# A change to a kernel

A Trainium2 kernel in raw Bass for eight cores. Each change is traced through the code before it is run; then its result is given, and at the end why.

## The inputs

From the reference program:

~~~python
kernel_name = 'mk_adj_preln_d1_adj_r2_b5b278'
_drawn_inputs = setup_inputs
def setup_inputs(seed: int=0):
    np.random.seed(seed)
    _w = jnp.asarray
    def _rec_inputs():
        import jax
        import jax.numpy as jnp
        _gk = jax.random.key(seed)
        x = -0.0001538 + 1 * jax.random.normal(jax.random.fold_in(_gk, 1), (8, 1024, 384), jnp.float32)
        _a = jax.random.bernoulli(jax.random.fold_in(_gk, 2), 0.00195312, (8, 1024, 1024))
        _af = _a.astype(jnp.float32)
        _af = _af * jax.random.uniform(jax.random.fold_in(_gk, 3), (8, 1024, 1024), jnp.float32, 0.05, 0.999992)
        adj = _af
        return (x, adj)
    x, adj = _rec_inputs()
    def _L0_gnn_setup():
        import jax, jax.numpy as jnp
        import numpy as np
        B, N, D, H = (8, 512, 384, 12)
        HD = D // H
        def _split_heads(x):
            b, n, _ = x.shape
            return x.reshape(b, n, H, HD).transpose(0, 2, 1, 3)
        key = jax.random.key(seed)
        ks = jax.random.split(key, 10)
        input_graph = jax.random.normal(ks[0], (B, N, D), dtype=jnp.float32)
        u = jax.random.uniform(ks[1], (B, N, N), dtype=jnp.float32)
        keep = jax.random.uniform(ks[2], (B, N, N)) < 0.15
        adj = jnp.where(keep, u, 0.0)
        s = 1.0 / np.sqrt(D)
        Wq = jax.random.normal(ks[3], (D, D), dtype=jnp.float32) * s
        bq = jnp.zeros((D,), dtype=jnp.float32)
        Wk = jax.random.normal(ks[4], (D, D), dtype=jnp.float32) * s
        bk = jnp.zeros((D,), dtype=jnp.float32)
        Wv = jax.random.normal(ks[5], (D, D), dtype=jnp.float32) * s
        bv = jnp.zeros((D,), dtype=jnp.float32)
        beta = jnp.asarray(0.1, dtype=jnp.float32)
        return {'input_graph': input_graph, 'adj': adj, 'Wq': Wq, 'bq': bq, 'Wk': Wk, 'bk': bk, 'Wv': Wv, 'bv': bv, 'beta': beta}
    _L0_gnn_all = _L0_gnn_setup()
    _L0_gnn_in = {k: v for k, v in _L0_gnn_all.items() if k in ('Wq', 'bq', 'Wk', 'bk', 'Wv', 'bv', 'beta')}
    del _L0_gnn_all
    return {'x': x, 'adj': adj, 'L0_gnn_Wq': _L0_gnn_in['Wq'], 'L0_gnn_bq': _L0_gnn_in['bq'], 'L0_gnn_Wk': _L0_gnn_in['Wk'], 'L0_gnn_bk': _L0_gnn_in['bk'], 'L0_gnn_Wv': _L0_gnn_in['Wv'], 'L0_gnn_bv': _L0_gnn_in['bv'], 'L0_gnn_beta': _L0_gnn_in['beta']}
def setup_inputs(seed=0):
    import zlib
    import numpy as np
    out = dict(_drawn_inputs(seed))
    spreads = {'L0_gnn_bq': (0.0, 0.776), 'L0_gnn_bk': (0.0, 0.8), 'L0_gnn_bv': (0.0, 0.1)}
    factors = {}
    for name, (base, spread) in spreads.items():
        noise = np.random.default_rng([zlib.crc32(name.encode()), seed]).standard_normal(out[name].shape)
        drawn = base * np.exp(spread * noise) if base else spread * noise
        out[name] = jnp.asarray(drawn.astype(out[name].dtype))
    for name, factor in factors.items():
        out[name] = (out[name] * factor).astype(out[name].dtype)
    return out
~~~

## The kernel

This version passes the check below. Parts that the changes do not touch are left out, as marked.

~~~python
import math
from contextlib import ExitStack
import concourse.bass as bass
from concourse import mybir
B, N, D, H = 8, 1024, 384, 12
HD = D // H
P = 128
NT = N // P
KC = D // P
GH = P // HD
NG = H // GH
CW = 512
NHALF = N // CW
TPH = CW // P
EPS = 1e-5
SCALE = 1.0 / math.sqrt(HD)
MASKED = 9.0e15
BIG = 3.0e38
TERMS = ((0, 0), (1, 0), (0, 1))
SK = len(TERMS) * HD
PAIR = 2
PAIRS = NT // PAIR
S_SLOTS = 2
P_SLOTS = 4
T_SLOTS = 2 * GH
UNITS = H * NT
PAIR_UNITS = PAIR * H
GROUP_UNITS = PAIR * GH
GROUPS = UNITS // GROUP_UNITS
BLOCKS = 2 * KC * NHALF
K_BLOCKS = KC * NHALF
LAST_UNITS = UNITS - GROUP_UNITS
ROUND = 4
ROUNDS = UNITS // ROUND
WEIGH_FROM = 3
T_BANKS = 3
K0, K1, Q0, Q1 = range(4)
BLOCK_ORDER = ((K0, 0), (Q0, 0), (K0, 1), (Q0, 1), (K1, 0), (K1, 1), (K0, 2), (K1, 2), (Q0, 2),
               (Q1, 0), (Q1, 1), (Q1, 2))
FIRST_OF_HALF1 = BLOCK_ORDER.index((K1, 0))
TURN_DURING = BLOCK_ORDER.index((Q0, 1))
LOW_LAST = (0, 2, 1)
FIRST_TILES = 2
W_PIECES = ((0, 1), (1, KC))
ADD_FROM = (0, 1, 2, 4, 5, GROUPS - 1)
LATE_V = 2
EARLY_BLOCKS = BLOCKS - KC
STD_TILES = ((0, 2), (2, TPH), (TPH, NT))
WARM_UP = 12
WARM_AFTER = 2
X_TILES = ((0, 2), (2, TPH), (TPH, NT))
DMA = 16
STACKED = DMA * len(TERMS)
DVE_MASKS = 2
def piece(c):
    return 0 if c == 0 else 1
def unit(u):
    pair, r = divmod(u, PAIR_UNITS)
    h, s = divmod(r, PAIR)
    if u >= LAST_UNITS:
        s, j = divmod(u - LAST_UNITS, GH)
        h = H - GH + j
    return PAIR * pair + s, h, s
def turned_to(u):
    t, h, s = unit(u)
    return (t // PAIR * H + h) % T_SLOTS, s
def visit(q):
    w = q - WEIGH_FROM
    return divmod(w, 2) if 0 <= w < 2 * (GROUPS - 1) else None
def finished(q):
    n, half = divmod(q - WEIGH_FROM, 2)
    return n if half == 1 and 0 <= n < GROUPS - 1 else None
def turned_order():
    order = []
    def turn(u, half):
        if 0 <= u < UNITS:
            order.append((u, half))
# ... lines 78 to 94 left out
    banks, last, here = {}, {}, {}
# ... lines 96 to 100 left out
T_BANK, T_BEFORE = turned_order()
def gnn_layer_kernel(nc, x, adj, Wq, bq, Wk, bk, Wv, bv, beta, out):
    fp32, f32r = mybir.dt.float32, mybir.dt.float32r
    ALU, ACT = mybir.AluOpType, mybir.ActivationFunctionType
    x_t, out_t, adj_t_rows = (a.rearrange("(p t) d -> p t d", t=NT) for a in (x, out, adj))
    ctx = ExitStack()
    with ctx:
        def sb(name, shape, where=ctx):
            return where.enter_context(nc.sbuf_tensor(name, shape, fp32))
        def bank(name, banks=1):
            return ctx.enter_context(nc.psum_tensor(name, [P, banks, CW], fp32))
        def sem(name):
            return ctx.enter_context(nc.semaphore(name))
        ident = sb("ident", [P, P])
        b_k, nbq = (sb(n, [P, KC]) for n in ("b_k", "nbq"))
        b_rows = sb("b_rows", [2 * KC, P])
        b_v = sb("b_v", [P, D])
# ... lines 118 to 132 left out
        ks = sb("ks", [SK, H, N])
        with ExitStack() as early:
            w_raw = [sb(f"w_raw{i}", [P, KC, D], early) for i in range(3)]
        qs = sb("qs", [SK, H, CW])
        with ExitStack() as early:
            wk = sb("wk", [P, 2, KC, D], early)
            k_stage = [sb("k_stage0", [P, 2, N], early)]
            hT0 = sb("hT0", [P, 2, KC, TPH, P], early)
            wv = sb("wv", [P, 2, KC, D], early)
            k_stage += [sb("k_stage1", [P, 2, N], early)]
            sb("unused", [P, CW], early)
            hT1 = sb("hT1", [P, 2, KC, TPH, P], early)
            wq = sb("wq", [P, 2, KC, D], early)
            k_stage += [sb("k_stage2", [P, 2, N], early)]
        q_stage = xb[:].rearrange("p t d -> p (t d)").rearrange("p (c s n) -> p c s n", s=2, c=KC)
        with ExitStack() as units:
            prob = [sb(f"prob{i}", [P, N], units) for i in range(P_SLOTS)]
            pT = [sb(f"pT{i}", [P, NT, PAIR, P], units) for i in range(T_SLOTS)]
        pT = pT[:4] + pT[-1:] + pT[4:-1]
        def stage(s, c, part):
            return k_stage[c][:, part, CW * s:CW * (s + 1)] if s < Q0 else q_stage[:, c, part]
        def by_key(a):
            return a[:].rearrange("p (k t) -> p t k", t=NT)
        def by_tile(a):
            return a[:].rearrange("p (t k) -> p t k", t=NT)
        def h_half(part, i, half):
            return (hT0, hT1)[half][:, part, i]
        def h_tile(part, t):
            return (hT0, hT1)[t // TPH][:, part, :, t % TPH]
        ps_s = bank("ps_s", 2 * S_SLOTS)
        ps_t = [bank(f"ps_t{i}") for i in range(T_BANKS)]
        ps_o = bank("ps_o")
        ps_h = (*ps_t, ps_o)
        ps_v = (ps_o, ps_t[2])
        def kq_bank(m):
            return ps_s[:, m % 4] if m < EARLY_BLOCKS else ps_o[:, 0]
        x_ld = [sem(f"x_ld{i}") for i in range(len(X_TILES))]
# ... lines 170 to 183 left out
        wv_hi, wv_lo = sem("wv_hi"), sem("wv_lo")
        kq_mm = sem("kq_mm")
        kq_hi, kq_lo = sem("kq_hi"), sem("kq_lo")
        st_k = [[sem(f"st_k{c}{j}") for j in range(GH)] for c in range(KC)]
        st_q0 = [[sem(f"st_q0{c}{j}") for j in range(GH)] for c in range(KC)]
        st_q1 = [sem(f"st_q1{j}") for j in range(GH)]
        v_mm, v_ev = sem("v_mm"), sem("v_ev")
        v_copied, v_biased = sem("v_copied"), sem("v_biased")
# ... lines 192 to 211 left out
        block = ctx.enter_context(nc.Block())
        def stack_q0(queue, c, j):
            for g, (_, b) in enumerate(TERMS):
                queue.dma_start(qs[HD * g:HD * (g + 1), GH * c + j, :],
                                stage(Q0, c, b)[HD * j:HD * (j + 1)]).then_inc(st_q0[c][j], DMA)
        @block.sync
        def _(sp):
            def load_x(i):
                tiles = slice(*X_TILES[i])
                sp.dma_start(xb[:, tiles, :], x_t[:, tiles, :]).then_inc(x_ld[i], DMA)
            def load_w(i, src, ld):
                sp.dma_start(w_raw[i][:], src.rearrange("(p c) n -> p c n", c=KC)).then_inc(ld, DMA)
            load_x(0)
            load_x(1)
            load_w(0, Wk, wk_ld)
            load_w(1, Wq, wq_ld)
            for i, src in enumerate((bk, bq)):
                sp.dma_start(b_rows[KC * i:KC * (i + 1), :], src.rearrange("(c p) -> c p", p=P)).then_inc(b_ld, DMA)
            load_x(2)
            load_w(2, Wv, wv_ld)
            sp.dma_start(nbeta[:], beta.rearrange("(o n) -> o n", o=1).to_broadcast([P, 1])).then_inc(beta_ld, DMA)
            for t in range(DVE_MASKS):
                sp.dma_start(adj_early[t][:], adj_t_rows[:, t, :]).then_inc(adj_early_ld, DMA)
            sp.dma_start(b_v[:], bv.rearrange("(o n) -> o n", o=1).to_broadcast([P, D])).then_inc(bv_ld, DMA)
            def stack_k(c, j):
                for g, (a, _) in enumerate(TERMS):
                    sp.dma_start(ks[HD * g:HD * (g + 1), GH * c + j, :],
                                 k_stage[c][HD * j:HD * (j + 1), a]).then_inc(st_k[c][j], DMA)
            for c in range(KC):
                sp.wait_ge(kq_lo, BLOCK_ORDER.index((K1, c)) + 1)
                for j in range(GH):
                    stack_k(c, j)
            sp.wait_ge(kq_lo, BLOCK_ORDER.index((Q0, KC - 1)) + 1)
            for j in range(GH):
                stack_q0(sp, KC - 1, j)
            def stack_q1(j):
                for g, (_, b) in enumerate(TERMS):
                    sp.dma_start(qs[HD * g:HD * (g + 1), j::GH, :],
                                 q_stage[HD * j:HD * (j + 1), :, b]).then_inc(st_q1[j], DMA)
            def rows(a, pair):
                return a[:, PAIR * pair:PAIR * (pair + 1), :]
            for pair in range(PAIRS):
                if pair >= 1:
                    sp.wait_ge(out_st, DMA * pair)
                sp.dma_start(x_res[:], rows(x_t, pair)).then_inc(xr_ld, DMA)
                if pair == 1:
                    for j in range(GH):
                        sp.wait_ge(qk_done, PAIR_UNITS * pair + PAIR * (H - GH + j + 1))
                        if j == 0:
                            sp.wait_ge(kq_lo, BLOCKS)
                        stack_q1(j)
                if pair == PAIRS - 1:
                    sp.wait_ge(res_done, GROUPS - 1)
                    sp.dma_start(rows(out_t, pair)[:, :, 0:D - P], x_res[:, :, 0:D - P]).then_inc(out_st, DMA)
                    for s in range(PAIR):
                        sp.wait_ge(last_res_done, s + 1)
                        sp.dma_start(rows(out_t, pair)[:, s, D - P:D], x_res[:, s, D - P:D]).then_inc(out_st, DMA)
                else:
                    sp.wait_ge(res_done, NG * (pair + 1))
                    sp.dma_start(rows(out_t, pair), x_res[:]).then_inc(out_st, DMA)
            sp.wait_ge(out_st, DMA * (PAIRS + PAIR))
        @block.gpsimd
        def _(pool):
# ... lines 275 to 279 left out
            def load_adj(t):
                pool.dma_start(adj_t[:], adj_t_rows[:, t, :]).then_inc(adj_ld, DMA)
            def invert_std(i):
                part = slice(*STD_TILES[i])
                pool.wait_ge(ve_done, i + 1)
                nc.gpsimd.tensor_tensor(rstd[:, part], veps[:, part], expo[:, part], ALU.pow).then_inc(rstd_done, 1)
# ... lines 286 to 288 left out
            for c in range(KC):
                pool.wait_ge(wk_hi, piece(c) + 1)
                cols = slice(P * c, P * (c + 1))
                nc.gpsimd.tensor_tensor(wk[:, 1, :, cols].bitcast(f32r), w_raw[0][:, :, cols], wk[:, 0, :, cols],
                                        ALU.subtract).then_inc(wk_lo, 1)
            invert_std(2)
            load_adj(DVE_MASKS)
            for c in range(KC - 1):
                pool.wait_ge(kq_lo, BLOCK_ORDER.index((Q0, c)) + 1)
                if c == 0:
                    pool.wait_ge(wk_lo, KC)
                    pool.wait_ge(wq_lo, KC)
                else:
                    pool.wait_ge(wv_lo, 1)
                for j in range(GH):
                    stack_q0(pool, c, j)
            def add_x(n):
                pair, g = divmod(n, NG)
                pool.wait_ge(o_done, n + 1)
                pool.wait_ge(xr_ld, DMA * (pair + 1))
                cols = x_res[:, :, P * g:P * (g + 1)]
                nc.gpsimd.tensor_tensor(cols, o_sb[n % 2][:], cols, ALU.add).then_inc(res_done, 1)
            def finish_late():
                pool.wait_ge(bv_ld, DMA)
                for t in range(NT - LATE_V, NT):
                    pool.wait_ge(v_copied, t - (NT - LATE_V) + 1)
                    nc.gpsimd.tensor_tensor(v[:, t, :], v[:, t, :], b_v[:], ALU.add).then_inc(v_biased, 1)
            pool.wait_ge(m_done, DVE_MASKS)
            for t in range(DVE_MASKS, NT):
                m = mask[t % (2 * PAIR)]
                pool.wait_ge(adj_ld, DMA * (t - DVE_MASKS + 1))
                if t >= 2 * PAIR:
                    pool.wait_ge(max_done, PAIR_UNITS * (t // PAIR - 1))
                nc.gpsimd.tensor_scalar(by_tile(m), by_key(adj_t), 0.0, MASKED, ALU.is_le, ALU.mult).then_inc(m_part, 1)
                pool.wait_ge(m_part, 2 * (t - DVE_MASKS) + 1)
                nc.gpsimd.tensor_scalar(adj_t[:], adj_t[:], nbeta[:, 0:1], None, ALU.mult).then_inc(m_part, 1)
                pool.wait_ge(m_part, 2 * (t - DVE_MASKS) + 2)
                nc.gpsimd.tensor_tensor(by_tile(m), by_tile(m), by_key(adj_t), ALU.add).then_inc(m_done, 1)
                if t + 1 < NT:
                    pool.wait_ge(m_done, t + 1)
                    load_adj(t + 1)
                if t == DVE_MASKS:
# ... lines 331 to 335 left out
        def _(act):
            def split_wk(n):
                cols = slice(P * W_PIECES[n][0], P * W_PIECES[n][1])
                act.wait_ge(wk_ld, DMA)
                nc.scalar.copy(wk[:, 0, :, cols].bitcast(f32r), w_raw[0][:, :, cols]).then_inc(wk_hi, 1)
            def split_wq(n):
                cols = slice(P * W_PIECES[n][0], P * W_PIECES[n][1])
                act.wait_ge(wq_ld, DMA)
                nc.scalar.activation(wq[:, 0, :, cols].bitcast(f32r), w_raw[1][:, :, cols], ACT.Copy,
                                     scale=-SCALE).then_inc(wq_hi, 1)
            def split_h(t):
                act.wait_ge(ht_mm, t + 1)
                nc.scalar.activation(h_tile(0, t).bitcast(f32r),
                                     ps_h[t % 4][:, 0, 0:D].rearrange("p (c n) -> p c n", c=KC),
                                     ACT.Relu).then_inc(h_hi, 1)
            def stage_high(m):
                s, c = BLOCK_ORDER[m]
                act.wait_ge(kq_mm, m + 1)
                if m == 0:
                    act.wait_ge(b_moved, 2)
                if s == Q1:
                    for j in range(GH):
                        act.wait_ge(st_q0[c][j], STACKED)
                nc.scalar.activation(stage(s, c, 0).bitcast(f32r), kq_bank(m), ACT.Identity,
                                     bias=(b_k if s < Q0 else nbq)[:, c:c + 1]).then_inc(kq_hi, 1)
            split_h(0)
            split_h(1)
# ... lines 363 to 371 left out
            for t in range(TPH, NT):
                split_h(t)
            act.wait_ge(wv_ld, DMA)
            nc.scalar.copy(wv[:, 0].bitcast(f32r), w_raw[2][:]).then_inc(wv_hi, 1)
            for m in range(3, EARLY_BLOCKS):
                stage_high(m)
            def copy_v(t):
                act.wait_ge(v_mm, t + 1)
                nc.scalar.copy(v[:, t, :], ps_v[t % 2][:, 0, 0:D]).then_inc(v_copied, 1)
            def exponentials(u):
                t, h, s = unit(u)
                pair = t // PAIR
                act.wait_ge(max_done, u + 1)
                if u % PAIR_UNITS == 0 and pair >= 2:
                    act.wait_ge(ri_done, NG * (pair - 1))
                p = prob[u % P_SLOTS]
                nc.scalar.activation(p[:], p[:], ACT.Exp, bias=nmax[pair % 2][:, s, h:h + 1], scale=-1.0,
                                     accum_out=rsum[pair % 2][:, s, h:h + 1]).then_inc(exp_done, 1)
            def move_pt(u, half):
                act.wait_ge(t_done[half], u + 1)
                if u >= 2 * GROUP_UNITS:
                    act.wait_ge(pv_done, u // GROUP_UNITS - 1)
                if u in (4, 8):
                    for j in range(GH):
                        act.wait_ge(st_k[u // 4][j], STACKED)
                slot, s = turned_to(u)
                nc.scalar.copy(pT[slot][:, TPH * half:TPH * (half + 1), s],
                               ps_t[T_BANK[u, half]][:, 0].rearrange("p (k n) -> p k n", k=TPH)).then_inc(pt_moved[half], 1)
            def move_o(n):
                act.wait_ge(pv_done, n + 1)
                if n >= 2:
                    act.wait_ge(ot_done, n - 1)
                nc.scalar.copy(oT[n % 2][:], ps_o[:, 0, 0:PAIR * P].rearrange("p (s n) -> p s n", s=PAIR)).then_inc(o_moved, 1)
            def move_last_o(s):
                act.wait_ge(last_pv_done, s + 1)
                if s == 0:
                    act.wait_ge(ot_done, GROUPS - 2)
                nc.scalar.copy(oT[(GROUPS - 1) % 2][:, s], ps_s[:, s, 0:P]).then_inc(last_o_moved, 1)
            def move(u):
                if u >= 0:
                    move_pt(u, 1)
            for q in range(ROUNDS):
                u = ROUND * q
                exponentials(u)
                n = finished(q)
                if n is not None:
                    move_o(n)
                if q == 0:
                    copy_v(NT - LATE_V)
                exponentials(u + 1)
                if q == 0:
                    copy_v(NT - 1)
                if q < WEIGH_FROM:
                    stage_high(EARLY_BLOCKS + q)
                move(u - 2)
                move(u - 1)
                move(u)
                exponentials(u + 2)
                move(u + 1)
                exponentials(u + 3)
            move(UNITS - 2)
            move_o(GROUPS - 2)
            move_last_o(0)
            move(UNITS - 1)
            move_last_o(1)
        @block.vector
        def _(dve):
            def statistics(t):
                for i, (first, _) in enumerate(X_TILES):
                    if t == first:
                        dve.wait_ge(x_ld[i], DMA)
                nc.vector.bn_stats(stats[:, t, :], xb[:, t, :]).then_inc(bn_done, 1)
            def moments(i):
                tiles, part = range(*STD_TILES[i]), slice(*STD_TILES[i])
                for t in tiles:
                    dve.wait_ge(bn_done, t + 1)
                    nc.vector.bn_aggr(mv[:, t, :], stats[:, t, :]).then_inc(mv_done, 1)
                dve.wait_ge(mv_done, part.stop)
                nc.vector.tensor_scalar(veps[:, part], mv[:, part, 1], EPS, None, ALU.add).then_inc(ve_done, 1)
            def normalise(t):
                for i, (first, _) in enumerate(STD_TILES):
                    if t == first:
                        dve.wait_ge(rstd_done, i + 1)
                nc.vector.tensor_scalar(xb[:, t, :], xb[:, t, :], mv[:, t, 0:1], rstd[:, t:t + 1],
                                        ALU.subtract, ALU.mult).then_inc(xn_done, 1)
            def split_h(t):
                dve.wait_ge(h_hi, t + 1)
                nc.vector.scalar_tensor_tensor(h_tile(1, t).bitcast(f32r),
                                               ps_h[t % 4][:, 0, 0:D].rearrange("p (c n) -> p c n", c=KC), 0.0,
                                               h_tile(0, t), ALU.max, ALU.subtract).then_inc(h_lo, 1)
            def stage_low(m):
                s, c = BLOCK_ORDER[m]
                dve.wait_ge(kq_hi, m + 1)
                nc.vector.scalar_tensor_tensor(stage(s, c, 1).bitcast(f32r), kq_bank(m),
                                               (b_k if s < Q0 else nbq)[:, c:c + 1], stage(s, c, 0),
                                               ALU.add, ALU.subtract).then_inc(kq_lo, 1)
            def split_wq(c):
                cols = slice(P * c, P * (c + 1))
                dve.wait_ge(wq_hi, piece(c) + 1)
                nc.vector.scalar_tensor_tensor(wq[:, 1, :, cols].bitcast(f32r), w_raw[1][:, :, cols], -SCALE,
                                               wq[:, 0, :, cols], ALU.mult, ALU.subtract).then_inc(wq_lo, 1)
            def move_v(t):
                dve.wait_ge(v_mm, t + 1)
                nc.vector.tensor_tensor(v[:, t, :], ps_v[t % 2][:, 0, 0:D], b_v[:], ALU.add).then_inc(v_ev, 1)
            def make_mask(t):
                if t == 0:
                    dve.wait_ge(adj_early_ld, DMA * DVE_MASKS)
                nc.vector.tensor_scalar(by_tile(mask[t]), by_key(adj_early[t]), 0.0, MASKED, ALU.is_le, ALU.mult).then_inc(m_set, 1)
                dve.wait_ge(m_set, t + 1)
                nc.vector.scalar_tensor_tensor(by_tile(mask[t]), by_key(adj_early[t]), nbeta[:, 0:1], by_tile(mask[t]),
                                               ALU.mult, ALU.add).then_inc(m_done, 1)
            for i in range(2):
                for t in range(*STD_TILES[i]):
# ... lines 485 to 490 left out
            dve.wait_ge(b_mm, 1)
            nc.vector.tensor_copy(b_k[:], ps_s[:, 3, 0:KC]).then_inc(b_moved, 1)
            nc.vector.tensor_scalar(nbq[:], ps_s[:, 3, KC:2 * KC], -SCALE, None, ALU.mult).then_inc(b_moved, 1)
            split_wq(0)
            for t in range(TPH, NT):
                statistics(t)
            moments(2)
            split_wq(1)
            stage_low(0)
            for t in range(TPH, NT):
                normalise(t)
            stage_low(1)
            for t in range(TPH, NT):
                split_h(t)
            stage_low(2)
            stage_low(3)
            split_wq(2)
            stage_low(4)
            dve.wait_ge(wv_hi, 1)
            nc.vector.tensor_tensor(wv[:, 1].bitcast(f32r), w_raw[2][:], wv[:, 0], ALU.subtract).then_inc(wv_lo, 1)
            dve.wait_ge(beta_ld, DMA)
            nc.vector.tensor_scalar(nbeta[:], nbeta[:], -1.0, None, ALU.mult).then_inc(c_neg, 1)
            dve.wait_ge(c_neg, 1)
            for m in range(5, EARLY_BLOCKS):
                if m - 5 < DVE_MASKS:
                    make_mask(m - 5)
                stage_low(m)
            dve.wait_ge(bv_ld, DMA)
            for t in range(NT - LATE_V):
                move_v(t)
            def masked_max(u):
                t, h, s = unit(u)
                dve.wait_ge(qk_done, u + 1)
                if u >= P_SLOTS:
                    dve.wait_ge(t_done[1], u - P_SLOTS + 1)
                if h == 0:
                    dve.wait_ge(m_done, t + 1)
                b = 2 * (u % S_SLOTS)
                nc.vector.tensor_tensor_reduce(
                    out=prob[u % P_SLOTS][:], in0=ps_s[:, b:b + 2, :],
                    in1=mask[t % (2 * PAIR)][:].rearrange("p (a n) -> p a n", a=2), scale=1.0, scalar=BIG,
                    op0=ALU.add, op1=ALU.min, accum_out=nmax[t // PAIR % 2][:, s, h:h + 1]).then_inc(max_done, 1)
            def move_pt(u, half):
                dve.wait_ge(t_done[half], u + 1)
                if u >= 2 * GROUP_UNITS:
                    dve.wait_ge(pv_done, u // GROUP_UNITS - 1)
                if u in (4, 8):
                    for j in range(GH):
                        dve.wait_ge(st_k[u // 4][j], STACKED)
                slot, s = turned_to(u)
                nc.vector.tensor_copy(pT[slot][:, TPH * half:TPH * (half + 1), s],
                                      ps_t[T_BANK[u, half]][:, 0].rearrange("p (k n) -> p k n", k=TPH)).then_inc(pt_moved[half], 1)
            def invert_sums(n):
                pair, g = divmod(n, NG)
                dve.wait_ge(exp_done, GROUP_UNITS * (n + 1))
                if n >= 2:
                    dve.wait_ge(o_done, n - 1)
                nc.vector.reciprocal(rinv[n % 2][:], rsum[pair % 2][:, :, GH * g:GH * (g + 1)]).then_inc(ri_done, 1)
            def divide(n):
                dve.wait_ge(ri_done, n + 1)
                dve.wait_ge(ot_done, n + 1)
                if n >= 2:
                    dve.wait_ge(res_done, n - 1)
                nc.vector.tensor_tensor(o_sb[n % 2][:].rearrange("p s (h d) -> p (s h) d", h=GH),
                                        ps_t[T_BANK[n, "o"]][:, 0, 0:PAIR * P].rearrange("p (h d) -> p h d", d=HD),
                                        rinv[n % 2][:].rearrange("p s h -> p (s h)").unsqueeze(2).to_broadcast([P, PAIR * GH, HD]),
                                        ALU.mult).then_inc(o_done, 1)
            def invert_last_sums(s):
                dve.wait_ge(exp_done, LAST_UNITS + GH * (s + 1))
                if s == 0:
                    dve.wait_ge(o_done, GROUPS - 2)
                nc.vector.reciprocal(rinv[(GROUPS - 1) % 2][:, s], rsum[(PAIRS - 1) % 2][:, s, H - GH:H]).then_inc(last_ri_done, 1)
            def divide_last(s):
                dve.wait_ge(last_ri_done, s + 1)
                dve.wait_ge(last_ot_done, s + 1)
                if s == 0:
                    dve.wait_ge(res_done, GROUPS - 2)
                nc.vector.tensor_tensor(o_sb[(GROUPS - 1) % 2][:, s].rearrange("p (h d) -> p h d", h=GH),
                                        ps_s[:, 2 + s, 0:P].rearrange("p (h d) -> p h d", d=HD),
                                        rinv[(GROUPS - 1) % 2][:, s].unsqueeze(2).to_broadcast([P, GH, HD]),
                                        ALU.mult).then_inc(last_o_done, 1)
            def add_last_x(s):
                dve.wait_ge(last_o_done, s + 1)
                if s == 0:
                    dve.wait_ge(xr_ld, DMA * PAIRS)
                cols = x_res[:, s, D - P:D]
                nc.vector.tensor_tensor(cols, o_sb[(GROUPS - 1) % 2][:, s], cols, ALU.add).then_inc(last_res_done, 1)
            def move(u):
                if u >= 0:
                    move_pt(u, 0)
            for q in range(ROUNDS):
# ... lines 582 to 585 left out
                move(u - 1)
                masked_max(u + 2)
                move(u)
                if q < WEIGH_FROM:
                    stage_low(EARLY_BLOCKS + q)
                masked_max(u + 3)
                move(u + 1)
                n = finished(q)
# ... lines 594 to 606 left out
        def _(pe):
            pe.wait_ge(c_set, 3)
            def warm(times):
                for _ in range(times):
                    nc.tensor.matmul(ps_s[:, 1, 0:P], ident[:], ident[:], start=True, stop=True)
            def turn_h(t):
                pe.wait_ge(xn_done, t + 1)
                if t >= 4:
                    pe.wait_ge(h_lo, t - 3)
                for c in range(KC):
                    last = nc.tensor.transpose(ps_h[t % 4][:, 0, P * c:P * (c + 1)],
                                               xb[:, t, :].rearrange("p (n c) -> p c n", c=KC)[:, c], ident[:])
                last.then_inc(ht_mm, 1)
            def order_of_terms(m):
                return LOW_LAST if m < FIRST_OF_HALF1 else tuple(range(len(TERMS)))
            def project_kq(m, n):
                s, c = BLOCK_ORDER[m]
                half, w = s % 2, (wk if s < Q0 else wq)
                a, b = TERMS[n]
                terms = order_of_terms(m)
                if n == 0:
                    if m == EARLY_BLOCKS:
                        pe.wait_ge(v_copied, 1)
                    elif m > EARLY_BLOCKS:
                        pe.wait_ge(kq_lo, m)
                    elif m >= 4:
                        pe.wait_ge(kq_lo, m - 3)
                    if m == 3:
                        pe.wait_ge(b_moved, 2)
                if m == FIRST_OF_HALF1:
                    pe.wait_ge(h_lo if b else h_hi, NT)
                if s == K0:
                    pe.wait_ge(wk_lo if a else wk_hi, c + 1 if a else piece(c) + 1)
                if s == Q0:
                    pe.wait_ge(wq_lo if a else wq_hi, c + 1 if a else piece(c) + 1)
                for i in range(KC):
                    last = nc.tensor.matmul(kq_bank(m), w[:, a, i, P * c:P * (c + 1)].bitcast(f32r),
                                            h_half(b, i, half).bitcast(f32r),
                                            start=(n == i == 0), stop=(n == terms[-1] and i == KC - 1))
                if n == terms[-1]:
                    last.then_inc(kq_mm, 1)
            def project_first(n, tiles):
                a, b = TERMS[n]
                pe.wait_ge(wk_lo if a else wk_hi, 1)
                pe.wait_ge(h_lo if b else h_hi, tiles.stop)
                for i in range(KC):
                    last = nc.tensor.matmul(ps_s[:, 0, P * tiles.start:P * tiles.stop], wk[:, a, i, 0:P].bitcast(f32r),
                                            hT0[:, b, i, tiles.start:tiles.stop].bitcast(f32r),
                                            start=(n == i == 0), stop=(n == LOW_LAST[-1] and i == KC - 1))
                if n == LOW_LAST[-1] and tiles.stop == TPH:
                    last.then_inc(kq_mm, 1)
            def turn_biases():
                pe.wait_ge(b_ld, 2 * DMA)
                nc.tensor.transpose(ps_s[:, 3, 0:2 * KC], b_rows[:], ident[0:2 * KC, 0:2 * KC]).then_inc(b_mm, 1)
            def project_v(t):
                if t == 0:
                    pe.wait_ge(wv_lo, 1)
                if t >= 2:
                    pe.wait_ge(v_ev, t - 1)
                for n, (a, b) in enumerate(TERMS):
                    for i in range(KC):
                        last = nc.tensor.matmul(ps_v[t % 2][:, 0, 0:D], h_tile(a, t)[:, i].bitcast(f32r),
                                                wv[:, b, i].bitcast(f32r),
                                                start=(n == i == 0), stop=(n == len(TERMS) - 1 and i == KC - 1))
                last.then_inc(v_mm, 1)
            def scores(u):
                t, h, s = unit(u)
                if u == 0:
                    for j in range(GH):
                        pe.wait_ge(st_k[0][j], STACKED)
                if t == 0:
                    pe.wait_ge(st_k[h // GH][h % GH], STACKED)
                    pe.wait_ge(st_q0[h // GH][h % GH], STACKED)
                if t == TPH and h < GH:
                    pe.wait_ge(st_q1[h], STACKED)
                if u == 0:
                    pe.wait_ge(kq_lo, EARLY_BLOCKS)
                if u >= S_SLOTS:
                    pe.wait_ge(max_done, u - S_SLOTS + 1)
                for k in range(NHALF):
                    last = nc.tensor.matmul(ps_s[:, 2 * (u % S_SLOTS) + k],
                                            qs[:, h, P * (t % TPH):P * (t % TPH + 1)].bitcast(f32r),
                                            ks[:, h, CW * k:CW * (k + 1)].bitcast(f32r), start=True, stop=True)
                last.then_inc(qk_done, 1)
            def wait_bank(turned):
                last = T_BEFORE[turned]
                if last is None:
                    if T_BANK[turned] == 2:
                        pe.wait_ge(v_copied, LATE_V)
                elif last[1] == "o":
                    pe.wait_ge(o_done, last[0] + 1)
                else:
                    pe.wait_ge(pt_moved[last[1]], last[0] + 1)
            def turn_probs(u, half):
                if half == 0:
                    pe.wait_ge(exp_done, u + 1)
                wait_bank((u, half))
                for k in range(TPH):
                    cols = slice(CW * half + P * k, CW * half + P * (k + 1))
                    last = nc.tensor.transpose(ps_t[T_BANK[u, half]][:, 0, P * k:P * (k + 1)], prob[u % P_SLOTS][:, cols], ident[:])
                last.then_inc(t_done[half], 1)
            def weigh_values(n, half):
                g = n % NG
                pe.wait_ge(pt_moved[half], GROUP_UNITS * (n + 1))
                if half == 0:
                    if n >= 1:
                        pe.wait_ge(o_moved, n)
                    else:
                        pe.wait_ge(kq_lo, BLOCKS)
                        pe.wait_ge(v_ev, NT - LATE_V)
                        pe.wait_ge(v_biased, LATE_V)
                for k in range(TPH * half, TPH * (half + 1)):
                    for j in range(GH):
                        h = GH * g + j
                        last = nc.tensor.matmul(ps_o[HD * j:HD * (j + 1), 0, 0:PAIR * P], v[:, k, HD * h:HD * (h + 1)],
                                                pT[(GH * n + j) % T_SLOTS][:, k], start=(k == 0), stop=(k == NT - 1))
                if half == 1:
                    last.then_inc(pv_done, 1)
            def weigh_last_values(s):
                pe.wait_ge(max_done, UNITS - 1)
# ... lines 727 to 734 left out
            def turn_last_output(s):
                pe.wait_ge(last_o_moved, s + 1)
                pe.wait_ge(max_done, UNITS)
                nc.tensor.transpose(ps_s[:, 2 + s, 0:P], oT[(GROUPS - 1) % 2][:, s], ident[:]).then_inc(last_ot_done, 1)
            def turn_output(n):
                pe.wait_ge(o_moved, n + 1)
                wait_bank((n, "o"))
                for s in range(PAIR):
                    last = nc.tensor.transpose(ps_t[T_BANK[n, "o"]][:, 0, P * s:P * (s + 1)], oT[n % 2][:, s], ident[:])
                last.then_inc(ot_done, 1)
# ... lines 745 to 759 left out
                    if m == TURN_DURING and i < 2:
                        for t in (TPH + 2 * i, TPH + 2 * i + 1):
                            turn_h(t)
            for t in range(NT - LATE_V - 1):
                project_v(t)
            scores(0)
            project_v(NT - LATE_V - 1)
            scores(1)
            project_v(NT - LATE_V)
            def turn(u, half):
                if u >= 0:
                    turn_probs(u, half)
            for q in range(ROUNDS):
                u = ROUND * q
                if q > 0:
                    scores(u)
                turn(u - 3, 0)
                turn(u - 3, 1)
                n = finished(q - 1)
                if n is not None:
                    turn_output(n)
                if q > 0:
                    scores(u + 1)
                else:
                    scores(2)
                    project_v(NT - 1)
                    scores(3)
                if q < WEIGH_FROM:
                    for n in range(len(TERMS)):
                        project_kq(EARLY_BLOCKS + q, n)
                else:
                    weigh_values(*visit(q))
                turn(u - 2, 0)
                turn(u - 1, 0)
                turn(u - 2, 1)
                if q > 0:
                    scores(u + 2)
                turn(u - 1, 1)
                turn(u, 0)
                if q > 0:
                    scores(u + 3)
                turn(u, 1)
            turn(UNITS - 3, 0)
            turn(UNITS - 3, 1)
# ... lines 804 to 813 left out
BATCHED = ("x", "adj")
SHARED = ("L0_gnn_Wq", "L0_gnn_bq", "L0_gnn_Wk", "L0_gnn_bk", "L0_gnn_Wv", "L0_gnn_bv", "L0_gnn_beta")
def kernel(**inputs):
# ... lines 817 to 821 left out
    for name in BATCHED + SHARED:
# ... lines 823 to 826 left out
        args.append(nc.dram_tensor(f"in_{name}", one.shape, mybir.dt.from_np(one.dtype), kind="ExternalInput").ap())
    args.append(nc.dram_tensor("out", (N, D), mybir.dt.float32, kind="ExternalOutput").ap())
# ... lines 829 to 832 left out
~~~

## The check

Each version is built for the chip and then run in the instruction-level simulator with its race detector on. The run must end, and the outputs must be finite and agree with the reference within bounds. A version can fail by a data race, a semaphore race, a deadlock, NaN or inf, wrong values, a read of memory that it has not written, or a refusal by the build. The simulator fills memory that was never written with NaN and refuses most reads of bytes that still belong to an earlier tile. The race detector takes semaphore waits and drains, with what follows from them, as order. Queue order serves between TensorE's matmuls and transposes, except in the row-tile case below; on another engine it does not order a compute instruction's write after an earlier compute instruction's read, whatever the distance. It also counts as data races, when nothing orders them, two engines on one PSUM bank and 32-partition quadrant, reads included; two matmuls from different row tiles of one tiling mode into one bank and quadrant; and two Pool instructions in which different Q7 cores both read or both write the same 16 partitions, the cores being counted from each operand's start partition. A wait on an engine's compute instruction covers its earlier compute instructions. Most reads of SBUF or PSUM bytes last written under another tensor's name are refused, padding included.

## Change 1, to the kernel above

~~~diff
--- before.py
+++ after.py
@@ -43,10 +43,12 @@
 FIRST_TILES = 2
 W_PIECES = ((0, 1), (1, KC))
 ADD_FROM = (0, 1, 2, 4, 5, GROUPS - 1)
-LATE_V = 2
+LATE_V = 3
+FIRST_LATE = NT - LATE_V
 EARLY_BLOCKS = BLOCKS - KC
 STD_TILES = ((0, 2), (2, TPH), (TPH, NT))
 WARM_UP = 12
+LATE_AT = ((1, 3), (0, 1), (0, 1))
 WARM_AFTER = 2
 X_TILES = ((0, 2), (2, TPH), (TPH, NT))
 DMA = 16
@@ -163,7 +165,8 @@
         ps_t = [bank(f"ps_t{i}") for i in range(T_BANKS)]
         ps_o = bank("ps_o")
         ps_h = (*ps_t, ps_o)
-        ps_v = (ps_o, ps_t[2])
+        def v_bank(t):
+            return ps_t[2][:, 0, 0:D] if t % 2 and t <= FIRST_LATE else ps_o[:, 0, 0:D]
         def kq_bank(m):
             return ps_s[:, m % 4] if m < EARLY_BLOCKS else ps_o[:, 0]
         x_ld = [sem(f"x_ld{i}") for i in range(len(X_TILES))]
@@ -184,6 +187,7 @@
         wv_hi, wv_lo = sem("wv_hi"), sem("wv_lo")
         kq_mm = sem("kq_mm")
         kq_hi, kq_lo = sem("kq_hi"), sem("kq_lo")
+        late_full, late_hi, late_lo = sem("late_full"), sem("late_hi"), sem("late_lo")
         st_k = [[sem(f"st_k{c}{j}") for j in range(GH)] for c in range(KC)]
         st_q0 = [[sem(f"st_q0{c}{j}") for j in range(GH)] for c in range(KC)]
         st_q1 = [sem(f"st_q1{j}") for j in range(GH)]
@@ -258,7 +262,7 @@
                     for j in range(GH):
                         sp.wait_ge(qk_done, PAIR_UNITS * pair + PAIR * (H - GH + j + 1))
                         if j == 0:
-                            sp.wait_ge(kq_lo, BLOCKS)
+                            sp.wait_ge(late_lo, KC)
                         stack_q1(j)
                 if pair == PAIRS - 1:
                     sp.wait_ge(res_done, GROUPS - 1)
@@ -310,9 +314,15 @@
                 nc.gpsimd.tensor_tensor(cols, o_sb[n % 2][:], cols, ALU.add).then_inc(res_done, 1)
             def finish_late():
                 pool.wait_ge(bv_ld, DMA)
-                for t in range(NT - LATE_V, NT):
-                    pool.wait_ge(v_copied, t - (NT - LATE_V) + 1)
+                for i in range(LATE_V):
+                    t, c = FIRST_LATE + i, BLOCK_ORDER[EARLY_BLOCKS + i][1]
+                    pool.wait_ge(v_copied, i + 1)
                     nc.gpsimd.tensor_tensor(v[:, t, :], v[:, t, :], b_v[:], ALU.add).then_inc(v_biased, 1)
+                    pool.wait_ge(late_full, i + 1)
+                    high, low = stage(Q1, c, 0), stage(Q1, c, 1)
+                    nc.gpsimd.tensor_copy(high.bitcast(f32r), low).then_inc(late_hi, 1)
+                    pool.wait_ge(late_hi, i + 1)
+                    nc.gpsimd.tensor_tensor(low.bitcast(f32r), low, high, ALU.subtract).then_inc(late_lo, 1)
             pool.wait_ge(m_done, DVE_MASKS)
             for t in range(DVE_MASKS, NT):
                 m = mask[t % (2 * PAIR)]
@@ -353,9 +363,6 @@
                 act.wait_ge(kq_mm, m + 1)
                 if m == 0:
                     act.wait_ge(b_moved, 2)
-                if s == Q1:
-                    for j in range(GH):
-                        act.wait_ge(st_q0[c][j], STACKED)
                 nc.scalar.activation(stage(s, c, 0).bitcast(f32r), kq_bank(m), ACT.Identity,
                                      bias=(b_k if s < Q0 else nbq)[:, c:c + 1]).then_inc(kq_hi, 1)
             split_h(0)
@@ -377,7 +384,14 @@
                 stage_high(m)
             def copy_v(t):
                 act.wait_ge(v_mm, t + 1)
-                nc.scalar.copy(v[:, t, :], ps_v[t % 2][:, 0, 0:D]).then_inc(v_copied, 1)
+                nc.scalar.copy(v[:, t, :], v_bank(t)).then_inc(v_copied, 1)
+            def stage_full(m):
+                s, c = BLOCK_ORDER[m]
+                act.wait_ge(kq_mm, m + 1)
+                for j in range(GH):
+                    act.wait_ge(st_q0[c][j], STACKED)
+                nc.scalar.activation(stage(s, c, 1), kq_bank(m), ACT.Identity,
+                                     bias=nbq[:, c:c + 1]).then_inc(late_full, 1)
             def exponentials(u):
                 t, h, s = unit(u)
                 pair = t // PAIR
@@ -416,19 +430,25 @@
                 n = finished(q)
                 if n is not None:
                     move_o(n)
-                if q == 0:
-                    copy_v(NT - LATE_V)
+                if q < LATE_V and LATE_AT[q][0] == 0:
+                    copy_v(FIRST_LATE + q)
                 exponentials(u + 1)
-                if q == 0:
-                    copy_v(NT - 1)
-                if q < WEIGH_FROM:
-                    stage_high(EARLY_BLOCKS + q)
+                if q < LATE_V and LATE_AT[q][0] == 1:
+                    copy_v(FIRST_LATE + q)
+                if q < WEIGH_FROM and LATE_AT[q][1] == 1:
+                    stage_full(EARLY_BLOCKS + q)
                 move(u - 2)
                 move(u - 1)
                 move(u)
                 exponentials(u + 2)
+                if q < LATE_V and LATE_AT[q][0] == 2:
+                    copy_v(FIRST_LATE + q)
+                if q < WEIGH_FROM and LATE_AT[q][1] == 2:
+                    stage_full(EARLY_BLOCKS + q)
                 move(u + 1)
                 exponentials(u + 3)
+                if q < WEIGH_FROM and LATE_AT[q][1] == 3:
+                    stage_full(EARLY_BLOCKS + q)
             move(UNITS - 2)
             move_o(GROUPS - 2)
             move_last_o(0)
@@ -472,7 +492,7 @@
                                                wq[:, 0, :, cols], ALU.mult, ALU.subtract).then_inc(wq_lo, 1)
             def move_v(t):
                 dve.wait_ge(v_mm, t + 1)
-                nc.vector.tensor_tensor(v[:, t, :], ps_v[t % 2][:, 0, 0:D], b_v[:], ALU.add).then_inc(v_ev, 1)
+                nc.vector.tensor_tensor(v[:, t, :], v_bank(t), b_v[:], ALU.add).then_inc(v_ev, 1)
             def make_mask(t):
                 if t == 0:
                     dve.wait_ge(adj_early_ld, DMA * DVE_MASKS)
@@ -516,7 +536,7 @@
                     make_mask(m - 5)
                 stage_low(m)
             dve.wait_ge(bv_ld, DMA)
-            for t in range(NT - LATE_V):
+            for t in range(FIRST_LATE):
                 move_v(t)
             def masked_max(u):
                 t, h, s = unit(u)
@@ -586,8 +606,6 @@
                 move(u - 1)
                 masked_max(u + 2)
                 move(u)
-                if q < WEIGH_FROM:
-                    stage_low(EARLY_BLOCKS + q)
                 masked_max(u + 3)
                 move(u + 1)
                 n = finished(q)
@@ -626,9 +644,9 @@
                 terms = order_of_terms(m)
                 if n == 0:
                     if m == EARLY_BLOCKS:
-                        pe.wait_ge(v_copied, 1)
+                        pe.wait_ge(v_ev, FIRST_LATE)
                     elif m > EARLY_BLOCKS:
-                        pe.wait_ge(kq_lo, m)
+                        pe.wait_ge(v_copied, m - EARLY_BLOCKS + 1)
                     elif m >= 4:
                         pe.wait_ge(kq_lo, m - 3)
                     if m == 3:
@@ -661,11 +679,13 @@
             def project_v(t):
                 if t == 0:
                     pe.wait_ge(wv_lo, 1)
-                if t >= 2:
+                if 2 <= t <= FIRST_LATE:
                     pe.wait_ge(v_ev, t - 1)
+                elif t > FIRST_LATE:
+                    pe.wait_ge(late_full, t - FIRST_LATE)
                 for n, (a, b) in enumerate(TERMS):
                     for i in range(KC):
-                        last = nc.tensor.matmul(ps_v[t % 2][:, 0, 0:D], h_tile(a, t)[:, i].bitcast(f32r),
+                        last = nc.tensor.matmul(v_bank(t), h_tile(a, t)[:, i].bitcast(f32r),
                                                 wv[:, b, i].bitcast(f32r),
                                                 start=(n == i == 0), stop=(n == len(TERMS) - 1 and i == KC - 1))
                 last.then_inc(v_mm, 1)
@@ -692,7 +712,7 @@
                 last = T_BEFORE[turned]
                 if last is None:
                     if T_BANK[turned] == 2:
-                        pe.wait_ge(v_copied, LATE_V)
+                        pe.wait_ge(v_copied, 1)
                 elif last[1] == "o":
                     pe.wait_ge(o_done, last[0] + 1)
                 else:
@@ -712,8 +732,8 @@
                     if n >= 1:
                         pe.wait_ge(o_moved, n)
                     else:
-                        pe.wait_ge(kq_lo, BLOCKS)
-                        pe.wait_ge(v_ev, NT - LATE_V)
+                        pe.wait_ge(late_full, KC)
+                        pe.wait_ge(v_ev, FIRST_LATE)
                         pe.wait_ge(v_biased, LATE_V)
                 for k in range(TPH * half, TPH * (half + 1)):
                     for j in range(GH):
@@ -760,44 +780,45 @@
                     if m == TURN_DURING and i < 2:
                         for t in (TPH + 2 * i, TPH + 2 * i + 1):
                             turn_h(t)
-            for t in range(NT - LATE_V - 1):
+            for t in range(FIRST_LATE - 1):
                 project_v(t)
             scores(0)
-            project_v(NT - LATE_V - 1)
             scores(1)
-            project_v(NT - LATE_V)
+            project_v(FIRST_LATE - 1)
+            def project_late(q):
+                for n in range(len(TERMS)):
+                    project_kq(EARLY_BLOCKS + q, n)
             def turn(u, half):
                 if u >= 0:
                     turn_probs(u, half)
-            for q in range(ROUNDS):
+            scores(2)
+            project_v(FIRST_LATE)
+            scores(3)
+            turn(0, 0)
+            turn(0, 1)
+            project_late(0)
+            for q in range(1, ROUNDS):
                 u = ROUND * q
-                if q > 0:
-                    scores(u)
+                scores(u)
                 turn(u - 3, 0)
                 turn(u - 3, 1)
                 n = finished(q - 1)
                 if n is not None:
                     turn_output(n)
-                if q > 0:
-                    scores(u + 1)
-                else:
-                    scores(2)
-                    project_v(NT - 1)
-                    scores(3)
+                if q < LATE_V:
+                    project_v(FIRST_LATE + q)
+                scores(u + 1)
                 if q < WEIGH_FROM:
-                    for n in range(len(TERMS)):
-                        project_kq(EARLY_BLOCKS + q, n)
+                    project_late(q)
                 else:
                     weigh_values(*visit(q))
                 turn(u - 2, 0)
                 turn(u - 1, 0)
                 turn(u - 2, 1)
-                if q > 0:
-                    scores(u + 2)
+                scores(u + 2)
                 turn(u - 1, 1)
                 turn(u, 0)
-                if q > 0:
-                    scores(u + 3)
+                scores(u + 3)
                 turn(u, 1)
             turn(UNITS - 3, 0)
             turn(UNITS - 3, 1)
~~~

### Trace

1. The hunks in order.
 - Constants: `LATE_V` goes 2 to 3, `FIRST_LATE` = 8 - 3 = 5, and `LATE_AT` is new.
 - `v_bank(t)` replaces `ps_v`: t = 1, 3, 5 use ps_t[2]; t = 0, 2, 4, 6, 7 use ps_o.
 - New semaphores `late_full`, `late_hi`, `late_lo`.
 - SP: `stack_q1` waits `late_lo` 3 instead of `kq_lo` 12.
 - Pool `finish_late`: three bias adds, and the high/low split of the Q1 blocks in q_stage.
 - ACT: `stage_high` loses its Q1 branch; `stage_full` writes the whole value into `stage(Q1, c, 1)`; `copy_v` and `stage_full` are placed by `LATE_AT`.
 - DVE: `move_v` covers t = 0..4; the late `stage_low` is gone.
 - PE: new waits in `project_kq`, `project_v`, `wait_bank`, `weigh_values`; `project_v(6)` moves to q = 1 and `project_v(7)` to q = 2.

2. PSUM bank ps_o: do v tiles and Q1 blocks collide? The PE order there is v(4), block 9, v(6), block 10, v(7), block 11.
 - Block 9 has `pe.wait_ge(v_ev, FIRST_LATE)`, so `move_v(4)` has read.
 - v(6) waits `late_full` 1, so `stage_full(9)` has read.
 - Block 10 waits `v_copied` 2 = `copy_v(6)`; v(7) waits `late_full` 2; block 11 waits `v_copied` 3.
 - The first `weigh_values` waits `late_full` 3.
 Each handover carries its own wait.

3. Bank ps_t[2]: v(5) waits `v_ev` 4, so `move_v(3)` is done. The first turn in bank 2 waits `v_copied` 1, which is `copy_v(5)`. That is the last v tile in this bank, so lowering the count from 2 to 1 is sound.

4. The Q1 staging. Removed waits: `stage_high` dropped its `st_q0` waits, but `stage_full` has them: `act.wait_ge(st_q0[c][j], STACKED)`. ACT then writes the low part, Pool waits `late_full` i + 1 and writes the high part, waits `late_hi` i + 1, and overwrites low in place. Pool is ordered behind the stacking DMAs through ACT. Both Pool operands start at partition 0 and lie in SBUF, so each core keeps its own partitions. SP waits `late_lo` 3 before reading. `nbq` was awaited by ACT at m = 0. This closes for order; Pool already writes f32r outputs in `wk_lo`.

5. Is there a cycle in the first rounds?
 - ACT q = 0: exp 0, exp 1, `copy_v(5)`, move(0), exp 2, move(1), exp 3, `stage_full(9)`.
 - move(1) needs turn(1,1), in PE q = 1 before `project_v(6)`. PE gets there after `scores(4)`, which needs `max_done` 3; nothing in that stretch needs `late_full`.
 - exp 3 needs `masked_max(3)`, from `scores(3)`, issued before the loop. `stage_full(9)` then needs block 9, already issued, and `project_v(6)` is released.
 - ACT q = 1: exp 4, `copy_v(6)`, exp 5, `stage_full(10)`, move(2), move(3). exp 5 needs `scores(5)`, after `project_v(6)`. Block 10 needs `copy_v(6)`.
 - DVE lines 582 to 585 are left out; they presumably hold the remaining `masked_max` and `move` calls. No cycle is visible in the printed lines.

6. The moved reads: `project_v(6)` and `project_v(7)` read wv and hT1 later than before. Who else owns those bytes? wv lies in an `early` stack closed before `units` opens, so prob and pT take the same bytes. Per partition, from the start of that region:
 - wk 0 to 9216, k_stage0 to 17408, hT0 to 29696, wv to 38912, k_stage1 to 47104, unused to 49152, hT1 to 61440, wq to 70656, k_stage2 to 78848.
 - prob0..3 0 to 16384; then each pT is 8*2*128*4 = 8192: pT0 to 24576, pT1 to 32768, pT2 to 40960, pT3 to 49152, pT4 to 57344, and so on.
 The existing guards fit this layout: u = 4 waits `st_k[1]` (pT2 enters k_stage1) and u = 8 waits `st_k[2]` (slot 4 is the last pT, over k_stage2). So wv is overlapped by pT1 (bytes 29696 to 32768) and pT2 (32768 to 38912).

7. When are slots 1 and 2 written? `turned_to(u)` gives slot h in the first pair: u = 0, 1 slot 0; u = 2, 3 slot 1; u = 4, 5 slot 2.
 - `move_pt(2, 1)` on ACT writes the second half of pT1, bytes 28672 to 32768, in its s = 0 columns. It waits only for `t_done[1]` 3; nothing there waits for a v tile.
 - In the old order `project_v(7)` stood at q = 0, ahead of turn(2, 1), so `t_done` covered it.

8. Now the new PE order. q = 1: `scores(4)`, turn(1, both), `project_v(6)`, `scores(5)`, block 10, turn(2,0), turn(3,0), turn(2,1), `scores(6)`, turn(3,1), turn(4,0), `scores(7)`, turn(4,1). q = 2: `scores(8)`, turn(5,0), turn(5,1), then `project_v(7)`.
 - `project_v(6)` follows only turns of u = 0 and 1, which go to slot 0, over k_stage0 and hT0. wv is intact there.
 - `project_v(7)` follows turns for u = 2 to 5. Its own wait, `late_full` 2, comes before ACT's move(2) and does not hold that move back.

9. Could the moves simply be late, so that wv is still whole? After turn(2,1) come (3,1), (4,0), (4,1), (5,0), (5,1) in only three ps_t banks, and `wait_bank` makes a reuse wait for `pt_moved` of the former user. The body of `turned_order` is partly left out, but five later turns on three banks cannot all be issued without reusing the bank of (2,1). So PE itself waits for `pt_moved[1]` 3 before `project_v(7)`. The overwrite is thus ordered before the read, on every schedule.

10. The first matmul of `project_v(7)` reads `wv[:, 0, 0]`, bytes 29696 to 31232. In pT1, k = 5 covers 29696 to 30720, of which s = 0 takes 29696 to 30208, written by u = 2. Those bytes were last written under pT1's name and hold probabilities. The read is refused.

11. The remaining overlays: hT1 is first overwritten by slot 5 (u = 10, 11) and wq by slot 6 (u = 12, 13). Block 11 stands in q = 2 ahead of turn(6,0), so these are safe. Moves of u = 5 into pT2 may also be unordered against the low-part reads of wv in `project_v(7)`, a second fault that comes later in the same call. Pool's `finish_late` call lies in left-out lines.

12. Weighing: bank handovers, semaphore counts and the staging split hold. The stale read of wv in `project_v(7)` is certain and is met at its first matmul; the possible race on pT2 ranks behind it. Forecast: the run stops on a read of bytes that belong to another tensor, G.

Verdict before the run: it reads memory that it has not written, or goes out of bounds (chance of passing: 4 in 100).

### Result

The version read memory that it had not written, or went out of bounds.

~~~text
RuntimeError: Attempt to read data for sbuf tensor wv (id: 43) accessed memory that's potentially conflicting with
  - pT1 (line 111, 
~~~

## Trying a fix

Step 10 found this fault: the message names wv (id 43) as read and pT1, with its line 111, as conflicting; the rest is cut. A repair must keep wv outside slots 0 to 2, since a wait in `move_pt` would close the bank cycle of step 9.

~~~diff
--- before.py
+++ after.py
@@ -141,7 +141,7 @@
             k_stage = [sb("k_stage0", [P, 2, N], early)]
             hT0 = sb("hT0", [P, 2, KC, TPH, P], early)
+            k_stage += [sb("k_stage1", [P, 2, N], early)]
+            sb("unused", [P, CW + CW // 2], early)
             wv = sb("wv", [P, 2, KC, D], early)
-            k_stage += [sb("k_stage1", [P, 2, N], early)]
-            sb("unused", [P, CW], early)
             hT1 = sb("hT1", [P, 2, KC, TPH, P], early)
             wq = sb("wq", [P, 2, KC, D], early)
@@ -406,7 +406,7 @@
                 if u >= 2 * GROUP_UNITS:
                     act.wait_ge(pv_done, u // GROUP_UNITS - 1)
-                if u in (4, 8):
+                if u in (2, 8):
                     for j in range(GH):
-                        act.wait_ge(st_k[u // 4][j], STACKED)
+                        act.wait_ge(st_k[1 + u // 8][j], STACKED)
                 slot, s = turned_to(u)
                 nc.scalar.copy(pT[slot][:, TPH * half:TPH * (half + 1), s],
@@ -555,7 +555,7 @@
                 if u >= 2 * GROUP_UNITS:
                     dve.wait_ge(pv_done, u // GROUP_UNITS - 1)
-                if u in (4, 8):
+                if u in (2, 8):
                     for j in range(GH):
-                        dve.wait_ge(st_k[u // 4][j], STACKED)
+                        dve.wait_ge(st_k[1 + u // 8][j], STACKED)
                 slot, s = turned_to(u)
                 nc.vector.tensor_copy(pT[slot][:, TPH * half:TPH * (half + 1), s],
~~~

wv now starts at 40960, under slots 3 and 5, first filled from turns issued after `project_v(7)`. k_stage1 moves to 29696 to 37888, under slots 1 and 2, so its stacking wait moves to u = 2. The early buffers end at 79872, inside the 81920 of prob and pT. Those DMAs depend on no unit, so no cycle arises. Left-out calls, or a fault in the new Q1 split that the stop hid, remain the risk; a pass is likely. Chance of passing: 85 in 100.

The patched version passed the check.

The run confirms the new layout together with the guards at u = 2; neither hunk was tested alone, and the patched version was not run on a chip. The patch cures the fault: turns of u = 6 follow `project_v(7)`, so `t_done` orders the first moves over `wv` behind it. The late v tiles and the Q1 split stay. It gives up freedom at u = 2 and 3, whose moves now wait for `st_k[1]`. The cycle that the try names rests on step 9, thus partly on left-out lines of `turned_order`. The "must" of the try is too strong: `project_v(7)` issued ahead of turn(2, 1) would also put the read before the first move over `wv`, by way of `t_done`. That was not run.

## Why change 1 failed

The rule that decides comes from the check: most reads of bytes last written under another tensor's name are refused. In the passing kernel `project_v(NT - 1)` stood in round 0, before any turn of u = 2, so `t_done` held every move into slots 1 and 2 behind the last read of `wv`. Change 1 issues it in round 2, behind the turns of u = 2 to 5.

By the code, a chip would be harmed too: probabilities would replace weights in value tile 7 (not run).

The trace in hindsight. The forecast was right. Steps 6 to 8 decided it.

Step 9 does not prove "cannot all be issued without reusing the bank of (2,1)" by its count alone: as far as the printed lines show, the other two banks could take all five turns. Its conclusion survives, because a reuse on two banks must wait for (3,1) or (4,1), so for `pt_moved[1]` at 4 or more, which covers `move_pt(2, 1)`. That rests on `turned_order`, partly left out.

The result settles the stale read. The `pT2` race of step 11 is not shown by this run; the patched version lacks it, since `wv` no longer lies under `pT2`. Steps 5 and 11 rested partly on left-out lines.

To carry over. When a change delays the last read of a buffer whose bytes a later scope reuses, lay out both scopes in bytes and check that the new place of the read still precedes the first overwriting move, for example by a wait on the read itself or, where a compute instruction reads, on a later compute instruction of the reader's engine.
